# A change to a kernel

A Trainium2 kernel in raw Bass. Each change is traced through the code before it is run; then its result is given, and at the end why.

## The inputs

From the reference program:

~~~python
kernel_name = 'mk_vit_tower_cls_d1_tok_img256_r4_d1f86f'
~~~

The reference program's inputs, by name, type and shape:

~~~text
x: float32 [64, 64, 64, 1]
cls_tok: float32 [1, 1, 64]
L0_tok_p_w: float32 [3, 32]
L0_tok_p_b: float32 [32]
L0_tok_fw1: float32 [4, 32, 32, 12, 12, 2]
L0_tok_fw2: float32 [4, 32, 32, 12, 12, 2]
L0_tok_w_w: float32 [4, 32, 32]
L0_tok_w_b: float32 [4, 32]
L0_tok_bn_g: float32 [4, 32]
L0_tok_bn_b: float32 [4, 32]
L0_tok_q_w: float32 [32, 1]
L0_tok_q_b: float32 [1]
L0_attn_kln_weight: float32 [8, 1, 8]
L0_attn_kln_bias: float32 [8, 1, 8]
L0_attn_vln_weight: float32 [8, 1, 8]
L0_attn_vln_bias: float32 [8, 1, 8]
L0_ffn_router_w: float32 [8, 64]
L0_ffn_w1: float32 [8, 64, 64]
L0_ffn_b1: float32 [8, 64]
L0_ffn_w2: float32 [8, 64, 64]
L0_ffn_b2: float32 [8, 64]
~~~

## The kernel

This version passes the check below. Parts that the changes do not touch are left out, as marked.

~~~python
import numpy as np
import concourse.bass as bass
from concourse import mybir
from contextlib import ExitStack
BATCH, SIDE, CHANNELS, LAYERS = 64, 64, 32, 4
KX_HALF, KY = 12, 12
KX = 2 * KX_HALF
POSITIONS = SIDE * SIDE
QUAD = 4
QUADS = BATCH // QUAD
PAIRS = QUADS // 2
FEATURE_ROWS = 3
BN_EPS = 1e-5
HEADS, HEAD_DIM = 8, 8
DIM = HEADS * HEAD_DIM
EXPERTS = 8
TOKENS = SIDE + 1
LN_EPS = 1e-5
SLOTS = BATCH // 2 + 1
# ... lines 20 to 49 left out
def shape_tables():
# ... lines 51 to 55 left out
    ident = np.eye(128, dtype=np.float32)
# ... lines 57 to 59 left out
    heads = (head[:, None] == head[None, :]).astype(np.float32) / np.float32(TOKENS)
    heads = np.concatenate([heads, heads])
# ... lines 62 to 65 left out
def tower_kernel(nc, images, p_rows, p_cols, mode_w, conv_w, layer_cols, q_cols, cls_tok, head_rows,
# ... lines 67 to 70 left out
    AX = mybir.AxisListType
    raw_d = nc.dram_tensor("raw_maps", [LAYERS, QUADS, 128, POSITIONS], fp32, kind="Internal").ap()
    mixed_d = nc.dram_tensor("mixed_modes", [2 * KX, KY // 2, CHANNELS, 2 * BATCH], fp32, kind="Internal").ap()
    half_d = nc.dram_tensor("half_inverse", [KY * 2, 4, 16, BATCH * CHANNELS], fp32, kind="Internal").ap()
    tok_d = nc.dram_tensor("token_maps", [BATCH, 8, 512], fp32, kind="Internal").ap()
    ctx = ExitStack()
    with ctx:
        def sem(name):
# ... lines 79 to 92 stand in the diff
        at_part = take(2 * 48 * CHANNELS)
        at_w = take(2 * KX * 64)
        at_w2 = take(KX * 64)
        at_img = take(POSITIONS)
        at_half = take(2 * 2048)
        vin = [view(at_in + s * POSITIONS, POSITIONS) for s in range(2)]
        vmap = [view(at_map + s * POSITIONS, POSITIONS) for s in range(2)]
        modes = view(at_modes, KX * KY * BATCH).rearrange("p (y x b) -> p y x b", y=KY, x=KX)
        part = [view(at_part + s * 48 * CHANNELS, 48 * CHANNELS).rearrange("p (k c) -> p k c", c=CHANNELS)
# ... lines 102 to 120 left out
        ident, average, image_of = masks[:, 0:128], masks[:, 128:256], masks[:, 256:288]
        head_mask, falling = masks[:, 288:352], masks[:, 352:360]
# ... lines 123 to 136 left out
        qbias = view(take(1), 1)
        eps_col = view(take(1), 1)
        hrow = [view(at_map + s * 1024, 1024) for s in range(2)]
        tables_in = sem("tables_in")
        zeroed = sem("zeroed")
        grids_in = sem("grids_in")
        layer_in = sem("layer_in")
        t_ready = sem("t_ready")
        t_prod = sem("t_prod")
        e_copied = sems("e_copied")
        ld = [sems("ld_a"), sems("ld_b")]
        relu_done = sem("relu_done")
        transposed = sem("transposed")
        dft_full = sem("dft_full")
        part_a, part_v = sem("part_a"), sem("part_v")
        xs_full = sem("xs_full")
        modes_a, modes_v = sem("modes_a"), sem("modes_v")
        w_in = sems("w_in", 4)
        signed = sem("signed")
# ... lines 156 to 167 left out
        bn_v, bn_p, bn_s = sem("bn_v"), sem("bn_p"), sem("bn_s")
        bn_ready = sem("bn_ready")
        vchain = sem("vchain")
        proj_full, proj_ev, proj_st = sems("proj_full"), sems("proj_ev"), sems("proj_st")
        passed = sem("passed")
        from_one = [dft_full, xs_full, modes_a, modes_v, *out_ev, *stat_done, *map_st, *proj_ev, *proj_st]
        def past(n):
            return n + 1
        at_tail = at_small - 4 * SLOTS - 3 * SLOTS * HEADS
# ... lines 177 to 205 stand in the diff
        ln_sum, ln_root = sem("ln_sum"), sem("ln_root")
        n1_ready, kv_ready = sem("n1_ready"), sem("kv_ready")
# ... lines 208 to 223 stand in the diff
        def wait_full(eng, k):
# ... lines 225 to 352 stand in the diff
                    begin(k)
                    for c in range(0, n, 512):
                        w = min(512, n - c)
                        last = nc.tensor.matmul(ps[:, bank(k) + c // 512, 0:w], pick[0:24, 128 * p:128 * p + 128],
                                                combt[0:24, at + c:at + c + w], start=True, stop=True)
# ... lines 358 to 427 stand in the diff
            fall = falling.unsqueeze(1).broadcast_to([128, SLOTS, EXPERTS])
            logits = ps[:, bank(J_LOG), 0:SLOTS * EXPERTS]
            link(nc.vector.reduce_max(s1, e3(logits), AX.X))
            nc.vector.tensor_tensor(e3(g1), e3(logits), wide(s1), ALU.subtract).then_inc(job_ev[J_LOG % 2], 1)
            wait_evacuated(dve, J_LOG)
            dve.wait_ge(exp_out, 1)
            link(nc.vector.reduce_sum(s1, e3(g2), AX.X))
# ... lines 435 to 442 stand in the diff
            link(nc.vector.tensor_tensor(first, key, wide(s2), ALU.is_equal))
            link(nc.vector.scalar_tensor_tensor(out=other, in0=first, scalar=-2.0, in1=e3(g1), op0=ALU.mult,
                                                op1=ALU.add))
            link(nc.vector.reduce_max(s3, other, AX.X))
            link(nc.vector.tensor_tensor(flag, other, wide(s3), ALU.is_equal))
            link(nc.vector.tensor_tensor(key, flag, fall, ALU.mult))
            link(nc.vector.reduce_max(s2, key, AX.X))
# ... lines 450 to 454 left out
            link(nc.vector.reciprocal(s2, s4))
            link(nc.vector.tensor_tensor(flag, key, wide(s2), ALU.mult))
            def three(value, rest, half, outs):
                link(nc.vector.tensor_copy(half, value))
                link(nc.vector.tensor_copy(outs[0], half))
                link(nc.vector.tensor_tensor(rest, value, half, ALU.subtract))
                link(nc.vector.tensor_copy(half, rest))
# ... lines 462 to 470 stand in the diff
                    wait_full(dve, k)
# ... lines 472 to 481 stand in the diff
        def raw_half(l, q, h):
            if isinstance(l, int) and isinstance(q, int):
                return raw_d[l, q, :, 2048 * h:2048 * h + 2048]
            return raw_d[bass.ds(l, 1), bass.ds(q, 1), :, 2048 * h:2048 * h + 2048].rearrange("a b p n -> (a b p) n")
        def half(tile, h):
            return tile[:, 2048 * h:2048 * h + 2048]
        def y_step(l, q):
# ... lines 489 to 500 left out
        def _(sp):
            for s in from_one:
                sp.sem_inc(s, 1)
            for dst, src in ((img[0:BATCH, :], images), (fy.rearrange("p h n -> p (h n)"), fy_d), (fx, fx_d),
                             (ix[0:96, :], ix_d), (iy[0:96, :], iy_d), (masks, masks_d), (qcols, q_cols),
                             (pcol[0:32, :], p_cols), (p0, p_rows[0:1, :].broadcast_to([128, 32]))):
                sp.dma_start(dst, src).then_inc(tables_in, 16)
            sp.wait_ge(zeroed, 4)
            sp.dma_start(img[BATCH:BATCH + FEATURE_ROWS, :], grids_d).then_inc(grids_in, 16)
            sp.dma_start(prow[BATCH:BATCH + FEATURE_ROWS, :], p_rows[1:4, :]).then_inc(grids_in, 16)
            def layer_tables(l):
                for j in range(QUAD):
                    src = conv_w[l] if isinstance(l, int) else \
                        conv_w[bass.ds(l, 1), :, :].rearrange("a c o -> (a c) o")
                    sp.dma_start(wbd[32 * j:32 * j + 32, 32 * j:32 * j + 32], src).then_inc(layer_in, 16)
                src = layer_cols[l] if isinstance(l, int) else \
                    layer_cols[bass.ds(l, 1), :, :].rearrange("a p n -> (a p) n")
                sp.dma_start(lcols, src).then_inc(layer_in, 16)
            def weights(l, ky):
                src = mode_w[l, ky] if isinstance(l, int) else \
# ... lines 521 to 523 left out
            def mix(l):
# ... lines 525 to 540 left out
                sp.wait_ge(dft_full, past(2 * y_step(l, QUADS)))
                apart(sp)
                weights(l, 3)
                for p in range(KY // 2):
# ... lines 545 to 547 left out
                    for m in range(2):
                        for ri in range(2):
                            k = ri * KX + m * KX_HALF
                            sp.dma_start(mixed_d[k:k + KX_HALF, p, :, :].rearrange("k o n -> o k n"),
                                         view(at_map + POSITIONS + p % 2 * 1536, 1536)
                                         [64 * m + 32 * ri:64 * m + 32 * ri + 32]
                                         .rearrange("o (k n) -> o k n", n=2 * BATCH)).then_inc(mix_st[p % 2], 16)
# ... lines 555 to 564 left out
            def g_load(q, s):
                for x in range(4):
                    src = half_d[:, x, :, bass.ds(q * 128, 128)]
                    sp.dma_start(gtile[s][24 * x:24 * x + 24], src).then_inc(g_in[s], 16)
            def input_load(l, q, s, h):
                sp.dma_start(half(vin[s], h), raw_half(l - 1, q, h)).then_inc(ld[s][h], 16)
            def output_pass(l, first):
# ... lines 572 to 578 left out
                def steps(it, more):
                    for s in range(2):
                        q = 2 * it + s
                        for h in range(2):
                            if more:
                                sp.wait_ge(out_full[h], QUADS * l + q + 1)
# ... lines 585 to 590 left out
                            sp.wait_ge(out_ev[h], past(QUADS * l + q + 1))
# ... lines 592 to 595 left out
            def spectrum_pass(l):
                for s in range(2):
                    sp.wait_ge(map_st[s], past(32 * PAIRS * l))
# ... lines 599 to 608 left out
                sp.wait_ge(transposed, y_step(l, QUADS - 2) + 1)
# ... lines 610 to 612 left out
                sp.wait_ge(transposed, y_step(l, QUADS - 1) + 1)
# ... lines 614 to 620 left out
                spectrum_pass(l)
                layer_tables(l)
                mix(l)
                output_pass(l, False)
            for s in range(2):
                sp.wait_ge(map_st[s], past(32 * PAIRS * LAYERS))
# ... lines 627 to 646 stand in the diff
            def part_evac(l, q, s, c):
                for h in range(2):
                    act.wait_ge(dft_full, past(2 * c + h + 1))
                    if h == 0 and not isinstance(c, int):
                        act.wait_ge(xs_full, past(x_step(l, q) - 1))
                    for ri in range(2):
                        src = ps[0:64, 2 * h:2 * h + 2, 0:384].rearrange("p b (c n) -> p n b c", c=4)
# ... lines 654 to 657 left out
            def modes_evac(q, s, c):
                act.wait_ge(xs_full, past(c + 1))
                for j in range(2):
                    for ri in range(2):
                        src = ps[32 * j:32 * j + 32, 4 + 2 * s:6 + 2 * s, 0:288]\
                            .rearrange("p h (y r x) -> p h y r x", y=6, r=2)[:, :, :, ri, :]
                        dst = modes[32 * ri:32 * ri + 32, :, :, bass.ds(QUAD * q + j, 1)]\
# ... lines 665 to 688 left out
            def map_evac(l, it, s, h):
                act.wait_ge(out_full[h], QUADS * l + 2 * it + s + 1)
                if h == 0:
                    act.wait_ge(map_st[s], past(32 * (PAIRS * l + it)))
                    act.wait_ge(stat_done[s], past(PAIRS * l + it))
                nc.scalar.copy(half(vmap[s], h).rearrange("p (b n) -> p b n", b=4), ps[:, 4 * h:4 * h + 4, :])\
                    .then_inc(out_ev[h], 1)
            def norm_root(l):
                act.wait_ge(bn_p, 2 * l + 2)
                nc.scalar.activation(tiny[:, 3:4], ps[:, 1, 0:1], ACT.Sqrt, bias=eps_col).then_inc(bn_s, 1)
            act.wait_ge(zeroed, 5)
            part_evac(0, 0, 0, 0)
            act.wait_ge(xs_full, past(1))
            nc.scalar.copy(spect[:, 0:288], ps[:, 4, 0:288]).then_inc(modes_a, 1)
# ... lines 703 to 711 left out
            with act.Fori(1, LAYERS) as l:
                act.wait_ge(bn_ready, l)
# ... lines 714 to 740 left out
                        if not last or n < 4:
                            relu(2 * l - 1, it + n // 4, n % 4 // 2, n % 2)
                with act.Fori(0, PAIRS - 1) as it:
                    output(l, it, False)
                output(l, PAIRS - 1, True)
                norm_root(l)
# ... lines 747 to 758 stand in the diff
            def y_transform(l, q, s, c):
                pe.wait_ge(transposed, c + 1)
                blocks = vmap[s].rearrange("p (h d m) -> p h d m", h=2, d=16)
                for h in range(2):
                    if not isinstance(c, int):
                        pe.wait_ge(part_a, 2 * c + h - 1)
# ... lines 765 to 770 left out
            def x_transform(l, q, s, c, x):
                pe.wait_ge(part_a, 2 * c + 2)
                pe.wait_ge(part_v, 2 * c + 2)
                if not isinstance(x, int):
                    pe.wait_ge(modes_a, past(x - 1))
                    pe.wait_ge(modes_v, past(x - 1))
# ... lines 777 to 781 left out
            def mix(l):
                pe.wait_ge(modes_a, past(x_step(l, QUADS)))
                pe.wait_ge(modes_v, past(x_step(l, QUADS)))
                for what, n in MIX_ORDER:
# ... lines 786 to 797 left out
                    else:
                        pe.wait_ge(kx_in[n % 2], 32 * (RING // 2 * l + n // 2 + 1))
                        rows = kxin[n % 2][0:96].rearrange("k (o e b) -> k e b o", e=2, b=BATCH)
# ... lines 801 to 807 left out
            def map_out(l, it, s, stationary, source, ready):
                for h in range(2):
                    ready(h)
                    pe.wait_ge(out_ev[h], past(QUADS * l + 2 * it + s))
# ... lines 812 to 819 left out
                    if h == 0:
                        pe.wait_ge(g_in[s], 64 * (PAIRS * l + it + 1))
# ... lines 822 to 826 left out
            def norm_sums(l):
                for h in range(2):
                    pe.wait_ge(out_ev[h], past(QUADS * (l + 1)))
# ... lines 830 to 842 left out
            pe.wait_ge(modes_a, past(1))
            pe.wait_ge(modes_v, past(1))
            with pe.Fori(0, PAIRS) as it:
                for s in range(2):
                    pe.wait_ge(e_copied[s], it + 1)
                    pe.wait_ge(modes_a, past(2 * it + s))
# ... lines 849 to 892 left out
        def _(dve):
            links = [0]
            def link(ins):
                links[0] += 1
                ins.then_inc(vchain, 1)
                dve.wait_ge(vchain, links[0])
            def part_evac(l, q, s, c):
                for h in range(2):
# ... lines 901 to 903 left out
                    for ri in range(2):
                        src = ps[64:128, 2 * h:2 * h + 2, 0:384].rearrange("p b (c n) -> p n b c", c=4)
# ... lines 906 to 909 left out
            def modes_evac(q, s, c):
                dve.wait_ge(xs_full, past(c + 1))
                for j in range(2, 4):
                    for ri in range(2):
                        src = ps[32 * j:32 * j + 32, 4 + 2 * s:6 + 2 * s, 0:288]\
                            .rearrange("p h (y r x) -> p h y r x", y=6, r=2)[:, :, :, ri, :]
                        dst = modes[32 * ri:32 * ri + 32, :, :, bass.ds(QUAD * q + j, 1)]\
# ... lines 917 to 1064 left out
def laid_out(x, cls_tok, L0_tok_p_w, L0_tok_p_b, L0_tok_fw1, L0_tok_fw2, L0_tok_w_w, L0_tok_w_b, L0_tok_bn_g,
# ... lines 1066 to 1073 left out
    cols = np.stack([a(L0_tok_w_b), a(L0_tok_bn_g), a(L0_tok_bn_b)], axis=2)
# ... lines 1075 to 1101 left out
~~~

## The check

Each version is built for the chip and then run in the instruction-level simulator with its race detector on. The run must end, and the outputs must be finite and agree with the reference within bounds. A version can fail by a data race, a semaphore race, a deadlock, NaN or inf, wrong values, a read of memory that it has not written, or a refusal by the build. The simulator fills memory that was never written with NaN and refuses most reads of bytes that still belong to an earlier tile.

## Change 1, to the kernel above

~~~diff
--- before.py
+++ after.py
@@ -79,14 +79,21 @@
             return ctx.enter_context(nc.semaphore(name))
         def sems(name, n=2):
             return [sem(f"{name}{i}") for i in range(n)]
-        arena = ctx.enter_context(nc.sbuf_tensor("arena", [128, 53000], fp32))
+        with nc.sbuf_tensor("inputs", [128, 2 * POSITIONS], fp32) as inputs:
+            pass
+        PARTS_R = SLOTS * 128 + 2 * 512 + 2 * EXPERTS
+        parts_r = ctx.enter_context(nc.sbuf_tensor("parts_r", [128, PARTS_R], mybir.dt.float32r))
+        ctx.enter_context(nc.sbuf_tensor("rest_of_inputs", [128, 2 * POSITIONS - PARTS_R], fp32))
+        arena = ctx.enter_context(nc.sbuf_tensor("arena", [128, 53000 - 2 * POSITIONS], fp32))
         ps = ctx.enter_context(nc.psum_tensor("ps", [128, 8, 512], fp32))
         top = [0]
         def take(n):
             top[0] += n
             return top[0] - n
         def view(at, n):
-            return arena[:, at:at + n]
+            if at + n <= 2 * POSITIONS:
+                return inputs[:, at:at + n]
+            return arena[:, at - 2 * POSITIONS:at - 2 * POSITIONS + n]
         at_in = take(2 * POSITIONS)
         at_map = take(2 * POSITIONS)
         at_modes = take(KX * KY * BATCH)
@@ -177,29 +184,40 @@
         COLS = SLOTS * DIM
         MAPS = (BATCH // 2) * DIM
         TCOLS = SLOTS * 128
-        top[0] = 0
         tok = lambda n=COLS: view(take(n), n)
         as_slots = lambda t: t.rearrange("p (s d) -> p s d", d=DIM)
         as_heads = lambda t: t.rearrange("p (g d) -> p g d", d=HEAD_DIM)
-        h0, n1, dev, sq, kk, vk, hsum, h1, n2 = (tok() for _ in range(9))
+        bf16, fp32r = mybir.dt.bfloat16, mybir.dt.float32r
+        top[0] = at_map + 2048
+        h0, n1, dev, sq, kk, vk, hsum = (tok() for _ in range(7))
         n1t = view(take(TCOLS), TCOLS)
-        kvm = view(take(4096), 4096)
-        hid = [view(take(TCOLS), TCOLS) for _ in range(EXPERTS // 2)]
-        clsrow = hid[0][:, 0:4096]
+        hid = [n1t] + [view(take(TCOLS), TCOLS) for _ in range(EXPERTS // 2 - 1)]
         hrows = view(take(256), 256)
         router = view(take(EXPERTS), EXPERTS)
         w1 = view(take(512), 512)
         w2 = view(take(256), 256).rearrange("p (e d) -> p e d", d=DIM)
         b1 = view(take(4), 4)
         b2 = view(take(DIM), DIM)
-        clso = view(take(DIM), DIM)
-        bf16 = mybir.dt.bfloat16
         combt = view(take(TCOLS // 2), TCOLS // 2).bitcast(bf16)
         picks = view(take(512), 512)
         pick = view(take(256), 256).bitcast(bf16)
         b2p = [view(take(DIM // 2), DIM // 2).bitcast(bf16) for _ in range(3)]
         assert top[0] <= at_tail
-        comb3 = kk[:, 1320:2112].rearrange("p (s e) -> p s e", e=24)
+        h1, n2 = kk, vk
+        at_kk = at_map + 2048 + 4 * COLS
+        outt = view(at_kk, 2048 + 128)
+        top[0] = 0
+        def take_r(n):
+            at = take(n)
+            return parts_r[:, at:at + n]
+        n2r = take_r(TCOLS)
+        w1h, w1l, rth, rtl = take_r(512), take_r(512), take_r(EXPERTS), take_r(EXPERTS)
+        assert top[0] == PARTS_R
+        kvm = hid[1][:, 0:4096]
+        kvc = view(take(DIM), DIM)
+        clst = view(take(DIM), DIM)
+        assert top[0] <= at_map
+        comb3 = h0[:, 1320:2112].rearrange("p (s e) -> p s e", e=24)
         s1, s2, s3, s4 = (view(at_tail + SLOTS * i, SLOTS) for i in range(4))
         g1, g2, g3 = (view(at_tail + 4 * SLOTS + SLOTS * HEADS * i, SLOTS * HEADS) for i in range(3))
         tok_in = sem("tok_in")
@@ -208,16 +226,21 @@
         n2_ready = sem("n2_ready")
         job_full = sems("job_full")
         job_ev = sems("job_ev")
-        cls_in = sem("cls_in")
+        tok_st = sem("tok_st")
+        n2_high = sem("n2_high")
+        parted = sem("parted")
         exp_out = sem("exp_out")
         split_ready = sem("split_ready")
         out_ready = sem("out_ready")
         stored = sem("stored")
-        (J_N1T, J_N1T2, J_N1C, J_KV, J_KV2, J_CLS, J_CLS2, J_ATT, J_N2T, J_N2T2, J_N2C, J_LOG) = range(12)
-        J_UP = 12
-        J_CT = J_UP + 12
-        J_BC = J_CT + 3
+        (J_N1T, J_N1T2, J_N1C, J_KVC, J_KV, J_KV2, J_ATT, J_ATT2, J_CLS, J_CLST, J_N2T, J_N2T2, J_N2C, J_LOG,
+         J_UP) = range(15)
+        J_CT = J_UP + 9
+        J_BC = J_CT + 6
         J_OUT = J_BC + 12
+        def up_job(p, i):
+            return J_UP + 3 * p + i + (3 if p == 3 else 0)
+        QUARTER = BATCH // 8
         PARTS = ((0, 2048), (2048, 2048), (4096, 128))
         def bank(k):
             return 4 * (k % 2)
@@ -225,128 +248,166 @@
             eng.wait_ge(job_full[k % 2], k // 2 + 1)
         def wait_evacuated(eng, k):
             eng.wait_ge(job_ev[k % 2], k // 2 + 1)
-        def sync_tokens(sp):
-            for s in range(2):
-                sp.wait_ge(proj_st[s], past(64 * PAIRS))
-            sp.dma_start(as_slots(h0)[:, 0:BATCH // 2, :],
-                         tok_d.rearrange("(s e) r (u y) -> (e r u) s y", e=2, y=DIM)).then_inc(tok_in, 16)
+        def sync_constants(sp):
             sp.dma_start(as_slots(h0)[:, BATCH // 2, :], cls_tok.broadcast_to([128, DIM])).then_inc(tok_in, 16)
             sp.dma_start(hrows.rearrange("p (a d) -> p a d", a=4),
                          head_rows.unsqueeze(0).broadcast_to([128, 4, DIM])).then_inc(tok_in, 16)
-            sp.dma_start(router[0:64], router_t).then_inc(tok_in, 16)
-            sp.dma_start(w1[0:64].rearrange("p (e f) -> p e f", e=EXPERTS), w1_t).then_inc(tok_in, 16)
+            for i in range(2):
+                rows = slice(64 * i, 64 * i + 64)
+                sp.dma_start(router[rows], router_t).then_inc(tok_in, 16)
+                sp.dma_start(w1[rows].rearrange("p (e f) -> p e f", e=EXPERTS), w1_t).then_inc(tok_in, 16)
             sp.dma_start(w2, w2_rows).then_inc(tok_in, 16)
             sp.dma_start(b1, b1_cols).then_inc(tok_in, 16)
             sp.dma_start(picks[0:24], picks_d).then_inc(tok_in, 16)
             for i in range(3):
                 sp.dma_start(b2[8 * i:8 * i + 8], b2_rows).then_inc(tok_in, 16)
-            wait_evacuated(sp, J_CLS)
-            wait_evacuated(sp, J_CLS2)
-            for e in range(2):
-                sp.dma_start(clso[e:BATCH:2], clsrow[0:1, 2048 * e:2048 * e + 2048]
-                             .rearrange("a (b d) -> a b d", d=DIM)).then_inc(cls_in, 16)
-            sp.wait_ge(out_ready, 2)
+        def quarter_load(sp, c):
+            for s in range(2):
+                sp.wait_ge(proj_st[s], past(64 * 2 * (c + 1)))
+            sp.dma_start(as_slots(h0)[:, QUARTER * c:QUARTER * c + QUARTER, :],
+                         tok_d[16 * c:16 * c + 16].rearrange("(s e) r (u y) -> (e r u) s y", e=2, y=DIM))\
+              .then_inc(tok_st, 16)
+        def sync_tokens(sp):
             o = as_slots(dev)
-            for e in range(2):
-                sp.dma_start(out[e:BATCH:2, 1:TOKENS, :].rearrange("s t d -> t s d"),
-                             o[64 * e:64 * e + 64, 0:BATCH // 2, :]).then_inc(stored, 16)
+            for i in range(2):
+                sp.wait_ge(out_ready, i + 1)
+                for e in range(2):
+                    sp.dma_start(out[32 * i + e:32 * i + 32:2, 1:TOKENS, :].rearrange("s t d -> t s d"),
+                                 o[64 * e:64 * e + 64, 16 * i:16 * i + 16, :]).then_inc(stored, 16)
+            sp.wait_ge(out_ready, 3)
             sp.dma_start(out[:, 0, :], o[0:BATCH, BATCH // 2, :]).then_inc(stored, 16)
-            sp.wait_ge(stored, 48)
+            sp.wait_ge(stored, 80)
+        def spans(a, n):
+            return slice(a, a + n), slice(HEADS * a, HEADS * (a + n))
+        def first_roots(act, a, n, which):
+            step = 2 * (0 if a == BATCH // 2 else 1 + a // QUARTER) + which + 1
+            sl, hd = spans(a, n)
+            act.wait_ge(ln_sum, step)
+            if which == 0:
+                nc.scalar.activation(s3[:, sl], s2[:, sl], ACT.Sqrt, bias=eps_col, scale=1.0 / DIM)\
+                    .then_inc(ln_root, 1)
+            else:
+                nc.scalar.activation(g3[:, hd], g2[:, hd], ACT.Sqrt, bias=0.0, scale=1.0 / (HEAD_DIM - 1))\
+                    .then_inc(ln_root, 1)
         def scalar_tokens(act):
-            def root(k, dst, src, scale, bias):
-                act.wait_ge(ln_sum, k)
-                nc.scalar.activation(dst, src, ACT.Sqrt, bias=bias, scale=scale).then_inc(ln_root, 1)
             def evac(k, dst, rows, width):
                 wait_full(act, k)
                 src = ps[0:rows, bank(k):bank(k) + 4, :].rearrange("p b n -> p (b n)")[:, 0:width]
-                nc.scalar.copy(dst, src).then_inc(job_ev[k % 2], 1)
-            root(1, s3, s2, 1.0 / DIM, eps_col)
+                return nc.scalar.copy(dst, src)
+            def last_root(i, a, n):
+                act.wait_ge(ln_sum, 11 + i)
+                nc.scalar.activation(s3[:, a:a + n], s2[:, a:a + n], ACT.Sqrt, bias=eps_col, scale=1.0 / DIM)\
+                    .then_inc(ln_root, 1)
             for k, (at, n) in zip((J_N1T, J_N1T2, J_N1C), PARTS):
-                evac(k, n1t[0:64, at:at + n], 64, n)
-            root(2, g3, g2, 1.0 / (HEAD_DIM - 1), 0.0)
-            for k, at in ((J_CLS, 0), (J_CLS2, 2048)):
-                evac(k, clsrow[0:1, at:at + 2048], 1, 2048)
-            root(3, s3, s2, 1.0 / DIM, eps_col)
+                evac(k, n1t[0:64, at:at + n], 64, n).then_inc(job_ev[k % 2], 1)
+            last_root(0, 0, 16)
+            evac(J_CLS, clst[0:64], 64, BATCH).then_inc(job_ev[J_CLS % 2], 1)
+            last_root(1, 16, 17)
             for k, (at, n) in zip((J_N2T, J_N2T2, J_N2C), PARTS):
-                evac(k, n1t[0:64, at:at + n], 64, n)
+                evac(k, n2r[:, at:at + n], 128, n).then_inc(n2_high, 1)
             wait_evacuated(act, J_LOG)
             nc.scalar.activation(g2, g1, ACT.Exp).then_inc(exp_out, 1)
-            for p in range(EXPERTS // 2):
+            def gelu(p):
                 for i, (at, n) in enumerate(PARTS):
-                    k = J_UP + 3 * p + i
+                    k = up_job(p, i)
                     wait_full(act, k)
                     src = ps[:, bank(k):bank(k) + 4, :].rearrange("p b n -> p (b n)")[:, 0:n]
                     nc.scalar.activation(hid[p][:, at:at + n], src, ACT.Gelu, bias=b1[:, p:p + 1])\
                         .then_inc(job_ev[k % 2], 1)
+            for p in range(EXPERTS // 2 - 1):
+                gelu(p)
             for i, (at, n) in enumerate(PARTS):
-                evac(J_CT + i, combt[0:24, at:at + n], 24, n)
+                evac(J_CT + i, combt[0:24, at:at + n], 24, n).then_inc(job_ev[(J_CT + i) % 2], 1)
+            gelu(EXPERTS // 2 - 1)
+            evac(J_OUT, outt[:, 0:2048], 128, 2048).then_inc(job_ev[J_OUT % 2], 1)
+            evac(J_OUT + 1, outt[0:64, 2048:2176], 64, 128).then_inc(job_ev[(J_OUT + 1) % 2], 1)
         def tensor_tokens(pe):
             def begin(k):
                 pe.wait_ge(job_ev[k % 2], k // 2)
             def cols(k, rows, width):
                 return ps[rows, bank(k):bank(k) + 4, :].rearrange("p b n -> p (b n)")[:, 0:width]
-            def turn(k, tiles, source, rows=slice(0, 64)):
+            def turn(k, tiles, source, rows):
                 begin(k)
                 for i, t in enumerate(tiles):
                     last = nc.tensor.transpose(cols(k, rows, 2048)[:, 128 * i:128 * i + 128], source[:, t, :],
                                                ident)
                 last.then_inc(job_full[k % 2], 1)
             groups = (range(0, 16), range(16, 32), range(32, 33))
+            low, high = slice(0, 64), slice(64, 128)
             for s in range(2):
                 pe.wait_ge(proj_ev[s], past(PAIRS))
-            pe.wait_ge(tok_in, 16 * 11)
-            pe.wait_ge(n1_ready, 1)
+            pe.wait_ge(tok_in, 16 * 12)
+            pe.wait_ge(n1_ready, 5)
             for k, tiles in zip((J_N1T, J_N1T2, J_N1C), groups):
-                turn(k, tiles, as_slots(n1))
-            pe.wait_ge(kv_ready, 1)
+                turn(k, tiles, as_slots(n1), low)
+            pe.wait_ge(kv_ready, 5)
             k3, v3 = as_slots(kk), as_slots(vk)
+            begin(J_KVC)
+            nc.tensor.matmul(cols(J_KVC, low, 64), k3[low, BATCH // 2, :], v3[low, BATCH // 2, :], start=True,
+                             stop=True).then_inc(job_full[J_KVC % 2], 1)
             for e, k in ((0, J_KV), (1, J_KV2)):
                 begin(k)
                 rows = slice(64 * e, 64 * e + 64)
                 for t in range(BATCH // 2):
-                    dst = cols(k, slice(0, 64), 2048)[:, 64 * t:64 * t + 64]
-                    nc.tensor.matmul(dst, k3[rows, t, :], v3[rows, t, :], start=True, stop=False)
-                    last = nc.tensor.matmul(dst, k3[rows, BATCH // 2, :], v3[rows, BATCH // 2, :],
-                                            start=False, stop=True)
+                    last = nc.tensor.matmul(cols(k, low, 2048)[:, 64 * t:64 * t + 64], k3[rows, t, :],
+                                            v3[rows, t, :], start=True, stop=True)
                 last.then_inc(job_full[k % 2], 1)
+            wait_evacuated(pe, J_KV)
             wait_evacuated(pe, J_KV2)
-            for k, at in ((J_CLS, 0), (J_CLS2, 2048)):
+            for k, tiles in ((J_ATT, groups[0]), (J_ATT2, groups[1])):
                 begin(k)
-                for c in range(4):
-                    last = nc.tensor.matmul(ps[0:1, bank(k) + c, :], n1t[0:64, 4096:4097],
-                                            kvm[0:64, at + 512 * c:at + 512 * c + 512], start=True, stop=True)
+                for i, t in enumerate(tiles):
+                    for e in range(2):
+                        last = nc.tensor.matmul(cols(k, slice(64 * e, 64 * e + 64), 2048)[:, 64 * i:64 * i + 64],
+                                                n1t[0:64, 128 * t + 64 * e:128 * t + 64 * e + 64],
+                                                kvm[0:64, 2048 * e + 64 * t:2048 * e + 64 * t + 64],
+                                                start=True, stop=True)
                 last.then_inc(job_full[k % 2], 1)
-            begin(J_ATT)
+            begin(J_CLS)
             for b in range(BATCH):
-                t, e = b // 2, b % 2
-                last = nc.tensor.matmul(cols(J_ATT, slice(64 * e, 64 * e + 64), 2048)[:, 64 * t:64 * t + 64],
-                                        n1t[0:64, 128 * t + 64 * e:128 * t + 64 * e + 64],
-                                        kvm[0:64, 2048 * e + 64 * t:2048 * e + 64 * t + 64], start=True, stop=True)
-            last.then_inc(job_full[J_ATT % 2], 1)
-            pe.wait_ge(n2_ready, 1)
-            for k, tiles in zip((J_N2T, J_N2T2, J_N2C), groups):
-                turn(k, tiles, as_slots(n2))
+                at = 2048 * (b % 2) + 64 * (b // 2)
+                last = nc.tensor.matmul(cols(J_CLS, low, 64)[:, b:b + 1], kvm[0:64, at:at + 64],
+                                        n1t[0:64, 4096:4097], start=True, stop=True)
+            last.then_inc(job_full[J_CLS % 2], 1)
+            wait_evacuated(pe, J_CLS)
+            begin(J_CLST)
+            nc.tensor.transpose(cols(J_CLST, low, 64), clst[0:64], ident[0:64, 0:64])\
+                .then_inc(job_full[J_CLST % 2], 1)
+            for i, (k, tiles) in enumerate(zip((J_N2T, J_N2T2, J_N2C), groups)):
+                pe.wait_ge(n2_ready, min(i, 1) + 1)
+                begin(k)
+                for j, t in enumerate(tiles):
+                    for rows in (low, high):
+                        last = nc.tensor.matmul(cols(k, rows, 2048)[:, 128 * j:128 * j + 128], as_slots(n2)[:, t, :],
+                                                ident, start=True, stop=True)
+                last.then_inc(job_full[k % 2], 1)
             wait_evacuated(pe, J_N2C)
             wait_evacuated(pe, J_N2T2)
+            pe.wait_ge(parted, 4)
             begin(J_LOG)
             for t in range(SLOTS):
-                last = nc.tensor.matmul(cols(J_LOG, slice(0, 128), 264)[:, 8 * t:8 * t + 8],
-                                        n1t[0:64, 128 * t:128 * t + 128], router[0:64, :], start=True, stop=True)
+                for i, part in enumerate((rth, rtl)):
+                    last = nc.tensor.matmul(cols(J_LOG, slice(0, 128), 264)[:, 8 * t:8 * t + 8],
+                                            n2r[:, 128 * t:128 * t + 128], part, start=(i == 0), stop=(i == 1))
             last.then_inc(job_full[J_LOG % 2], 1)
-            for p in range(EXPERTS // 2):
+            def up(p):
                 for i, (at, n) in enumerate(PARTS):
-                    k = J_UP + 3 * p + i
+                    k = up_job(p, i)
                     begin(k)
-                    for c in range(0, n, 512):
-                        w = min(512, n - c)
-                        last = nc.tensor.matmul(ps[:, bank(k) + c // 512, 0:w], w1[0:64, 128 * p:128 * p + 128],
-                                                n1t[0:64, at + c:at + c + w], start=True, stop=True)
+                    for j, part in enumerate((w1h, w1l)):
+                        for c in range(0, n, 512):
+                            w = min(512, n - c)
+                            last = nc.tensor.matmul(ps[:, bank(k) + c // 512, 0:w], part[:, 128 * p:128 * p + 128],
+                                                    n2r[:, at + c:at + c + w], start=(j == 0), stop=(j == 1))
                     last.then_inc(job_full[k % 2], 1)
+            for p in range(EXPERTS // 2 - 1):
+                up(p)
             pe.wait_ge(split_ready, 1)
             for i, tiles in enumerate(groups):
-                turn(J_CT + i, tiles, comb3, rows=slice(0, 24))
-            wait_evacuated(pe, J_CT + 1)
-            wait_evacuated(pe, J_CT + 2)
+                turn(J_CT + i, tiles, comb3, slice(0, 24))
+            up(EXPERTS // 2 - 1)
+            for i in range(3):
+                wait_evacuated(pe, J_CT + i)
             for p in range(EXPERTS // 2):
                 for i, (at, n) in enumerate(PARTS):
                     k = J_BC + 3 * p + i
@@ -358,70 +419,120 @@
                     last.then_inc(job_full[k % 2], 1)
             wait_evacuated(pe, J_BC + 11)
             wait_evacuated(pe, J_BC + 10)
-            for k, tiles in ((J_OUT, range(32)), (J_OUT + 1, range(32, 33))):
+            for k, width, parts in ((J_OUT, 512, PARTS[0:2]), (J_OUT + 1, 128, PARTS[2:3])):
                 begin(k)
-                for i, t in enumerate(tiles):
-                    dst = cols(k, slice(0, 128), 2048)[:, 64 * i:64 * i + 64]
-                    for p in range(EXPERTS // 2):
-                        nc.tensor.matmul(dst, hid[p][:, 128 * t:128 * t + 128], w2[:, p, :], start=(p == 0),
-                                         stop=False)
-                    for i3 in range(3):
-                        last = nc.tensor.matmul(dst, combt[0:24, 128 * t:128 * t + 128], b2p[i3][0:24, :],
-                                                start=False, stop=(i3 == 2))
+                steps = [(w2[:, p, :], hid[p][:]) for p in range(EXPERTS // 2)]
+                steps += [(b2p[i3][0:24, :], combt[0:24]) for i3 in range(3)]
+                for j, (weights, tokens) in enumerate(steps):
+                    for c in range(parts[0][1] // width):
+                        for i, (at, n) in enumerate(parts):
+                            last = nc.tensor.matmul(ps[64 * i:64 * i + 64, bank(k) + c, 0:width], weights,
+                                                    tokens[:, at + width * c:at + width * c + width],
+                                                    start=(j == 0), stop=(j == len(steps) - 1))
                 last.then_inc(job_full[k % 2], 1)
+            begin(J_OUT + 2)
+            for c in range(16):
+                last = nc.tensor.transpose(cols(J_OUT + 2, slice(0, 128), 2048)[:, 128 * c:128 * c + 128],
+                                           outt[:, 128 * c:128 * c + 128], ident)
+            last.then_inc(job_full[(J_OUT + 2) % 2], 1)
+            begin(J_OUT + 3)
+            nc.tensor.transpose(cols(J_OUT + 3, slice(0, 128), 64), outt[0:64, 2048:2176], ident[0:64, 0:64])\
+                .then_inc(job_full[(J_OUT + 3) % 2], 1)
+        def vector_first_norms(dve, link, a, n, k):
+            sl, hd = spans(a, n)
+            at = slice(DIM * a, DIM * (a + n))
+            x3, d3, q3 = (as_slots(t)[:, sl, :] for t in (h0, dev, sq))
+            wide = lambda t: t[:, sl].unsqueeze(2).broadcast_to([128, n, DIM])
+            link(nc.vector.reduce_sum(s1[:, sl], x3, AX.X))
+            link(nc.vector.tensor_scalar(s4[:, sl], s1[:, sl], 1.0 / DIM, None, ALU.mult))
+            link(nc.vector.tensor_tensor(d3, x3, wide(s4), ALU.subtract))
+            link(nc.vector.tensor_tensor(sq[:, at], dev[:, at], dev[:, at], ALU.mult))
+            nc.vector.reduce_sum(s2[:, sl], q3, AX.X).then_inc(ln_sum, 1)
+            dve.wait_ge(ln_root, k)
+            link(nc.vector.reciprocal(s4[:, sl], s3[:, sl]))
+            link(nc.vector.tensor_tensor(as_slots(n1)[:, sl, :], d3, wide(s4), ALU.mult))
+            nc.vector.tensor_tensor(hsum[:, at], h0[:, at], n1[:, at], ALU.add).then_inc(n1_ready, 1)
+            n3, d3, q3 = (as_heads(t)[:, hd, :] for t in (n1, dev, sq))
+            wide = lambda t: t[:, hd].unsqueeze(2).broadcast_to([128, n * HEADS, HEAD_DIM])
+            link(nc.vector.reduce_sum(g1[:, hd], n3, AX.X))
+            link(nc.vector.tensor_scalar(g2[:, hd], g1[:, hd], 1.0 / HEAD_DIM, None, ALU.mult))
+            link(nc.vector.tensor_tensor(d3, n3, wide(g2), ALU.subtract))
+            link(nc.vector.tensor_tensor(sq[:, at], dev[:, at], dev[:, at], ALU.mult))
+            nc.vector.reduce_sum(g2[:, hd], q3, AX.X).then_inc(ln_sum, 1)
+            dve.wait_ge(ln_root, k + 1)
+            link(nc.vector.tensor_scalar(g1[:, hd], g3[:, hd], LN_EPS, None, ALU.add))
+            link(nc.vector.reciprocal(g2[:, hd], g1[:, hd]))
+            link(nc.vector.tensor_tensor(q3, d3, wide(g2), ALU.mult))
+            row = lambda i: hrows[:, 64 * i:64 * i + 64].unsqueeze(1).broadcast_to([128, n, DIM])
+            k3, v3, q3 = (as_slots(t)[:, sl, :] for t in (kk, vk, sq))
+            link(nc.vector.tensor_tensor(k3, q3, row(0), ALU.mult))
+            nc.vector.tensor_tensor(v3, q3, row(2), ALU.mult)
+            link(nc.vector.tensor_tensor(k3, k3, row(1), ALU.add))
+            last = nc.vector.tensor_tensor(v3, v3, row(3), ALU.add)
+            if a == BATCH // 2:
+                link(last)
+                last = nc.vector.tensor_scalar(vk[:, MAPS:COLS], vk[:, MAPS:COLS], 1.0 / 64, None, ALU.mult)
+            last.then_inc(kv_ready, 1)
         def vector_chain(dve, links):
             def link(ins):
                 links[0] += 1
                 ins.then_inc(vchain, 1)
                 dve.wait_ge(vchain, links[0])
-            def layer_norm(src, dst, k):
-                x3, d3 = as_slots(src), as_slots(dev)
-                wide = lambda t: t.unsqueeze(2).broadcast_to([128, SLOTS, DIM])
-                link(nc.vector.reduce_sum(s1, x3, AX.X))
-                link(nc.vector.tensor_scalar(s4, s1, 1.0 / DIM, None, ALU.mult))
-                link(nc.vector.tensor_tensor(d3, x3, wide(s4), ALU.subtract))
-                link(nc.vector.tensor_tensor(sq, dev, dev, ALU.mult))
-                nc.vector.reduce_sum(s2, as_slots(sq), AX.X).then_inc(ln_sum, 1)
-                dve.wait_ge(ln_root, k)
-                link(nc.vector.reciprocal(s4, s3))
-                link(nc.vector.tensor_tensor(as_slots(dst), d3, wide(s4), ALU.mult))
-            dve.wait_ge(tok_in, 16 * 11)
-            layer_norm(h0, n1, 1)
-            nc.vector.tensor_tensor(hsum, h0, n1, ALU.add).then_inc(n1_ready, 1)
-            n3, d3 = as_heads(n1), as_heads(dev)
-            wide = lambda t: t.unsqueeze(2).broadcast_to([128, SLOTS * HEADS, HEAD_DIM])
-            link(nc.vector.reduce_sum(g1, n3, AX.X))
-            link(nc.vector.tensor_scalar(g2, g1, 1.0 / HEAD_DIM, None, ALU.mult))
-            link(nc.vector.tensor_tensor(d3, n3, wide(g2), ALU.subtract))
-            link(nc.vector.tensor_tensor(sq, dev, dev, ALU.mult))
-            nc.vector.reduce_sum(g2, as_heads(sq), AX.X).then_inc(ln_sum, 1)
-            dve.wait_ge(ln_root, 2)
-            link(nc.vector.tensor_scalar(g1, g3, LN_EPS, None, ALU.add))
-            link(nc.vector.reciprocal(g2, g1))
-            link(nc.vector.tensor_tensor(as_heads(sq), d3, wide(g2), ALU.mult))
-            row = lambda i: hrows[:, 64 * i:64 * i + 64].unsqueeze(1).broadcast_to([128, SLOTS, DIM])
-            link(nc.vector.tensor_tensor(as_slots(kk), as_slots(sq), row(0), ALU.mult))
-            link(nc.vector.tensor_tensor(as_slots(kk), as_slots(kk), row(1), ALU.add))
-            link(nc.vector.tensor_tensor(as_slots(vk), as_slots(sq), row(2), ALU.mult))
-            link(nc.vector.tensor_tensor(as_slots(vk), as_slots(vk), row(3), ALU.add))
-            nc.vector.tensor_scalar(vk[:, MAPS:COLS], vk[:, MAPS:COLS], 1.0 / 64, None, ALU.mult)\
-                .then_inc(kv_ready, 1)
+            dve.wait_ge(tok_in, 16 * 12)
+            vector_first_norms(dve, link, BATCH // 2, 1, 1)
+            for c in range(4):
+                dve.wait_ge(tok_st, 16 * (c + 1))
+                vector_first_norms(dve, link, QUARTER * c, QUARTER, 3 + 2 * c)
+            for s in range(2):
+                dve.wait_ge(proj_full[s], PAIRS)
+                dve.wait_ge(proj_st[s], past(64 * PAIRS))
+            for whole, high, low in ((w1, w1h, w1l), (router, rth, rtl)):
+                nc.vector.tensor_copy(high, whole).then_inc(parted, 1)
+                dve.wait_ge(parted, 1 if whole is w1 else 3)
+                nc.vector.tensor_tensor(low, whole, high.bitcast(fp32), ALU.subtract).then_inc(parted, 1)
+            heads = lambda n: head_mask[0:64].unsqueeze(1).broadcast_to([64, n, DIM])
+            wait_full(dve, J_KVC)
+            link(nc.vector.tensor_tensor(kvc[0:64], ps[0:64, bank(J_KVC), 0:64], head_mask[0:64], ALU.mult))
+            dve.sem_inc(job_ev[J_KVC % 2], 1)
             for k, at in ((J_KV, 0), (J_KV2, 2048)):
                 wait_full(dve, k)
                 src = ps[0:64, bank(k):bank(k) + 4, :].rearrange("p b (i d) -> p (b i) d", d=DIM)
-                nc.vector.tensor_tensor(kvm[0:64, at:at + 2048].rearrange("p (i d) -> p i d", d=DIM), src,
-                                        head_mask[0:64].unsqueeze(1).broadcast_to([64, 32, DIM]), ALU.mult)\
+                dst = kvm[0:64, at:at + 2048].rearrange("p (i d) -> p i d", d=DIM)
+                link(nc.vector.tensor_tensor(dst, src, heads(32), ALU.mult))
+                nc.vector.tensor_tensor(dst, dst, kvc[0:64].unsqueeze(1).broadcast_to([64, 32, DIM]), ALU.add)\
                     .then_inc(job_ev[k % 2], 1)
-            wait_full(dve, J_ATT)
+            def last_norm(i, a, n):
+                x3, d3, q3 = (as_slots(t)[:, a:a + n, :] for t in (h1, dev, sq))
+                at = slice(DIM * a, DIM * (a + n))
+                wide = lambda t: t[:, a:a + n].unsqueeze(2).broadcast_to([128, n, DIM])
+                link(nc.vector.reduce_sum(s1[:, a:a + n], x3, AX.X))
+                link(nc.vector.tensor_scalar(s4[:, a:a + n], s1[:, a:a + n], 1.0 / DIM, None, ALU.mult))
+                link(nc.vector.tensor_tensor(d3, x3, wide(s4), ALU.subtract))
+                link(nc.vector.tensor_tensor(sq[:, at], dev[:, at], dev[:, at], ALU.mult))
+                nc.vector.reduce_sum(s2[:, a:a + n], q3, AX.X).then_inc(ln_sum, 1)
+                dve.wait_ge(ln_root, 11 + i)
+                link(nc.vector.reciprocal(s4[:, a:a + n], s3[:, a:a + n]))
+                nc.vector.tensor_tensor(as_slots(n2)[:, a:a + n, :], d3, wide(s4), ALU.mult).then_inc(n2_ready, 1)
+            def attended(k, at):
+                wait_full(dve, k)
+                nc.vector.tensor_tensor(h1[:, at:at + 1024], ps[:, bank(k):bank(k) + 2, :]
+                                        .rearrange("p b n -> p (b n)"), hsum[:, at:at + 1024], ALU.add)\
+                    .then_inc(job_ev[k % 2], 1)
+                wait_evacuated(dve, k)
+            attended(J_ATT, 0)
+            last_norm(0, 0, 16)
+            attended(J_ATT2, 1024)
             link(nc.vector.tensor_copy(h1[:, MAPS:COLS], hsum[:, MAPS:COLS]))
-            nc.vector.tensor_tensor(h1[:, 0:MAPS], ps[:, bank(J_ATT):bank(J_ATT) + 4, :]
-                                    .rearrange("p b n -> p (b n)"), hsum[:, 0:MAPS], ALU.add)\
-                .then_inc(job_ev[J_ATT % 2], 1)
-            wait_evacuated(dve, J_ATT)
-            dve.wait_ge(cls_in, 32)
-            link(nc.vector.tensor_tensor(h1[0:BATCH, MAPS:COLS], hsum[0:BATCH, MAPS:COLS], clso[0:BATCH], ALU.add))
-            layer_norm(h1, n2, 3)
-            nc.vector.tensor_tensor(hsum, h1, n2, ALU.add).then_inc(n2_ready, 1)
+            wait_full(dve, J_CLST)
+            nc.vector.tensor_tensor(h1[0:BATCH, MAPS:COLS], hsum[0:BATCH, MAPS:COLS], ps[0:64, bank(J_CLST), 0:64],
+                                    ALU.add).then_inc(job_ev[J_CLST % 2], 1)
+            wait_evacuated(dve, J_CLST)
+            last_norm(1, 16, 17)
+            for i, (k, (at, n)) in enumerate(zip((J_N2T, J_N2T2, J_N2C), PARTS)):
+                dve.wait_ge(n2_high, i + 1)
+                src = ps[64:128, bank(k):bank(k) + 4, :].rearrange("p b n -> p (b n)")[:, 0:n]
+                nc.vector.tensor_tensor(n2r[64:128, at:at + n], src, n2r[64:128, at:at + n].bitcast(fp32),
+                                        ALU.subtract).then_inc(job_ev[k % 2], 1)
             wait_full(dve, J_LOG)
             e3 = lambda t: t.rearrange("p (s e) -> p s e", e=EXPERTS)
             wide = lambda t: t.unsqueeze(2).broadcast_to([128, SLOTS, EXPERTS])
@@ -435,8 +546,8 @@
             link(nc.vector.reciprocal(s2, s1))
             link(nc.vector.tensor_tensor(e3(g1), e3(g2), wide(s2), ALU.mult))
             link(nc.vector.reduce_max(s1, e3(g1), AX.X))
-            first, other, key = e3(kk[:, 0:264]), e3(kk[:, 264:528]), e3(kk[:, 528:792])
-            second, flag = e3(kk[:, 792:1056]), e3(kk[:, 1056:1320])
+            first, other, key = e3(h0[:, 0:264]), e3(h0[:, 264:528]), e3(h0[:, 528:792])
+            second, flag = e3(h0[:, 792:1056]), e3(h0[:, 1056:1320])
             link(nc.vector.tensor_tensor(flag, e3(g1), wide(s1), ALU.is_equal))
             link(nc.vector.tensor_tensor(key, flag, fall, ALU.mult))
             link(nc.vector.reduce_max(s2, key, AX.X))
@@ -462,9 +573,10 @@
                 link(nc.vector.tensor_copy(outs[1], half))
                 link(nc.vector.tensor_tensor(rest, rest, half, ALU.subtract))
                 link(nc.vector.tensor_copy(outs[2], rest))
-            three(flag, key, e3(vk[:, 0:132].bitcast(bf16)), [comb3[:, :, 8 * i:8 * i + 8] for i in range(3)])
-            three(b2[0:24], vk[0:24, 132:196], vk[0:24, 196:228].bitcast(bf16), [t[0:24] for t in b2p])
+            three(flag, key, e3(n1[:, 0:132].bitcast(bf16)), [comb3[:, :, 8 * i:8 * i + 8] for i in range(3)])
+            three(b2[0:24], n1[0:24, 132:196], n1[0:24, 196:228].bitcast(bf16), [t[0:24] for t in b2p])
             nc.vector.tensor_copy(pick[0:24], picks[0:24]).then_inc(split_ready, 1)
+            nc.vector.tensor_tensor(hsum, h1, n2, ALU.add).then_inc(n2_ready, 1)
             for p in range(EXPERTS // 2):
                 for i, (at, n) in enumerate(PARTS):
                     k = J_BC + 3 * p + i
@@ -472,10 +584,16 @@
                     src = ps[:, bank(k):bank(k) + 4, :].rearrange("p b n -> p (b n)")[:, 0:n]
                     nc.vector.tensor_tensor(hid[p][:, at:at + n], hid[p][:, at:at + n], src, ALU.mult)\
                         .then_inc(job_ev[k % 2], 1)
-            for k, (at, n) in ((J_OUT, (0, MAPS)), (J_OUT + 1, (MAPS, DIM))):
-                wait_full(dve, k)
-                src = ps[:, bank(k):bank(k) + 4, :].rearrange("p b n -> p (b n)")[:, 0:n]
-                nc.vector.tensor_tensor(dev[:, at:at + n], src, hsum[:, at:at + n], ALU.add).then_inc(out_ready, 1)
+            dve.wait_ge(n2_ready, 3)
+            wait_full(dve, J_OUT + 2)
+            turned = ps[:, bank(J_OUT + 2):bank(J_OUT + 2) + 4, :].rearrange("p b (t h d) -> p h (b t) d", h=2, d=DIM)
+            for i in range(2):
+                here = slice(1024 * i, 1024 * i + 1024)
+                nc.vector.tensor_tensor(as_slots(dev[:, here]), turned[:, i], as_slots(hsum[:, here]), ALU.add)\
+                    .then_inc(out_ready, 1)
+            wait_full(dve, J_OUT + 3)
+            nc.vector.tensor_tensor(dev[:, MAPS:COLS], ps[:, bank(J_OUT + 3), 0:64], hsum[:, MAPS:COLS], ALU.add)\
+                .then_inc(out_ready, 1)
         block = ctx.enter_context(nc.Block())
         def apart(eng):
             eng.sem_inc(passed, 1)
@@ -627,20 +745,22 @@
             for s in range(2):
                 for h in range(2):
                     input_load(LAYERS, s, s, h)
-            def project(it, more):
-                for s in range(2):
-                    if more:
-                        sp.wait_ge(proj_full[s], it + 1)
-                        for h in range(2):
-                            input_load(LAYERS, 2 * it + s + 2, s, h)
-                    sp.wait_ge(proj_ev[s], past(it + 1))
-                    for c in range(4):
-                        dst = tok_d[bass.ds((2 * it + s) * QUAD, QUAD), c:c + 5:4, :]
-                        sp.dma_start(dst, hrow[s][32 * c:32 * c + QUAD].rearrange("j (r n) -> j r n", r=2))\
-                          .then_inc(proj_st[s], 16)
-            with sp.Fori(0, PAIRS - 1) as it:
-                project(it, True)
-            project(PAIRS - 1, False)
+            sp.wait_ge(bn_ready, LAYERS)
+            sync_constants(sp)
+            for q in range(QUADS):
+                s, it = q % 2, q // 2
+                if q + 2 < QUADS:
+                    sp.wait_ge(proj_full[s], it + 1)
+                    for h in range(2):
+                        input_load(LAYERS, q + 2, s, h)
+                sp.wait_ge(proj_ev[s], past(it + 1))
+                for c in range(4):
+                    dst = tok_d[QUAD * q:QUAD * q + QUAD, c:c + 5:4, :]
+                    sp.dma_start(dst, hrow[s][32 * c:32 * c + QUAD].rearrange("j (r n) -> j r n", r=2))\
+                      .then_inc(proj_st[s], 16)
+                if q % 4 == 0 and q:
+                    quarter_load(sp, q // 4 - 1)
+            quarter_load(sp, 3)
             sync_tokens(sp)
         @block.scalar
         def _(act):
@@ -747,12 +867,19 @@
             act.wait_ge(bn_v, 3 * LAYERS + 2)
             for s in range(2):
                 act.wait_ge(map_st[s], past(32 * PAIRS * LAYERS))
-            with act.Fori(0, PAIRS) as it:
-                for s in range(2):
-                    act.wait_ge(proj_full[s], it + 1)
-                    act.wait_ge(proj_st[s], past(64 * it))
-                    nc.scalar.activation(hrow[s].rearrange("p (r n) -> p r n", r=2), ps[:, 2 * s:2 * s + 2, :],
-                                         ACT.Identity, bias=qbias).then_inc(proj_ev[s], 1)
+            for q in range(QUADS):
+                s, it = q % 2, q // 2
+                act.wait_ge(proj_full[s], it + 1)
+                act.wait_ge(proj_st[s], past(64 * it))
+                nc.scalar.activation(hrow[s].rearrange("p (r n) -> p r n", r=2), ps[:, 2 * s:2 * s + 2, :],
+                                     ACT.Identity, bias=qbias).then_inc(proj_ev[s], 1)
+                if q == 1:
+                    first_roots(act, BATCH // 2, 1, 0)
+                    first_roots(act, BATCH // 2, 1, 1)
+                if q >= 4 and q % 2:
+                    first_roots(act, QUARTER * (q // 4 - 1), QUARTER, q // 2 % 2)
+            for k in range(2):
+                first_roots(act, QUARTER * 3, QUARTER, k)
             scalar_tokens(act)
         @block.tensor
         def _(pe):
~~~

### Trace

1. Hunks in order.
 - Allocation: `inputs` (8192 columns) is opened and closed. `parts_r` (float32r, 5264), `rest_of_inputs` (2928) and a shorter `arena` follow, and `view` is split at 8192.
 - Token buffers start at `at_map + 2048`. `h1, n2` become `kk, vk`; `kvm` is in `hid[1]`, `hid[0]` is `n1t`, and `outt` lies over `kk`/`vk`.
 - Jobs are renumbered; new semaphores are `tok_st`, `n2_high` and `parted`.
 - Sync: constants load early, then four quarter loads, then split stores.
 - Scalar: roots are interleaved with projection, with new evacuations.
 - Tensor: KVC, split ATT, CLS as columns, float32r LOG/UP, transposed OUT.
 - Vector: norms by quarter, splits of `w1`/`router`, late `hsum`.
 - Projection loops on Sync and Scalar are unrolled.

2. Space. PARTS_R = 4224+1024+16 = 5264, and 5264+2928 = 8192, so `arena` lands where column 8192 was. `kvc` and `clst` sit at 5264 and 5328, outside `parts_r`. Tokens: 10240 + 7·2112 = 25024; `n1t` to 29248; three `hid` to 41920; small tables to 45996. The old layout reached 48364 under the same assert, so the assert holds. A printed view crossing 8192 would be misplaced; `vin`, `vmap` and `hrow` do not cross. Left-out lines cannot be checked for direct `arena` use.

3. Early constants: do they overwrite live data? `sync_constants` writes `h0`'s class slot (in `vmap[1]`) and 41920 to 45996 (weights and `img`). Sync has passed `map_st` past 32·PAIRS·LAYERS and `sp.wait_ge(bn_ready, LAYERS)`. Images, weights and modes belong to earlier stages. Whether `bn_ready` reaches 4, and what lies just below `at_small` where `s1`..`g3` are now written during projection, stands in left-out lines. `bn_v` at `3 * LAYERS + 2` suggests one norm per layer. Increments on `tok_in`: 1+1+4+1+1+1+3 = 12, matching both waits.

4. Could `proj_st` be met by the wrong stores? At q=4, Sync issues its own store on `proj_st[0]` before `quarter_load(0)` waits past(128). That store followed `proj_ev[0]` past(3), and Scalar's evacuation there first waited `proj_st[0]` past(128). The threshold had already been crossed by q=0 and q=2. `proj_st[1]` has only q=1 and q=3 issued. At q=8 and q=12 the same pattern repeats, and the last load follows all 512 increments.

5. Can two quarter loads share `tok_st` in flight? Partial counts of 16 can mix, as the Trainium skill warns for two DMAs on one semaphore. `quarter_load(1)` comes after Scalar's q=8 evacuation. Scalar did the quarter 0 roots at q=5 and q=7, needing `ln_sum` 3 and 4, so Vector had passed `tok_st` 16. Quarter 2 at q=12 follows the roots at q=9 and q=11. Quarter 3 follows the q=15 evacuation, after the q=13 root with `ln_sum` 7, hence after `tok_st` 48. Only one load is ever outstanding against an unpassed wait.

6. Deadlock in interleaved roots. At q=1 Scalar waits `ln_sum` 1 and 2, needing only constants, issued before the loop. At q=5 it needs quarter 0, which Sync issues at q=4, needing Scalar's q=4 evacuation, already done. Steps: class slot 1,2; quarter c 3+2c and 4+2c; last norms 11,12. Vector waits match. No printed line puts Vector in the projection loop; it must reach the token chain before Scalar's q=1 wait is met.

7. Norm by slices. The unlinked `nc.vector.tensor_tensor(v3, q3, row(2), ALU.mult)` is read by the later `v3` add. Between them stands a linked `k3` add whose completion is awaited. The Trainium skill calls the Vector queue strict FIFO and says an intervening Vector op removes the stale read. `n1_ready` and `kv_ready` each reach 5.

8. Job numbers: N1 0–2, KVC 3, KV 4–5, ATT 6–7, CLS 8, CLST 9, N2 10–12, LOG 13, UP 14–22, CT 23–25, UP(3) 26–28, BC 29–40, OUT 41–44. Begin checks: job 9 needs `job_ev[1]` 4 (1,3,5,7); 13 needs 6; 29 needs 14; 42 needs 21; 43 needs 21 including 41; 44 needs 22. Each job has one evacuation increment, KVC's through `dve.sem_inc` after a link.

9. Attention. KVC sums 64 equal rows scaled by 1/64, masked, then added to the masked maps: the same sum as before. Scalar's last root 11 precedes CLS; Vector reaches `ln_sum` 11 after J_ATT alone, so no cycle forms. CLS column b uses `2048*(b%2)+64*(b//2)`; transposing puts image b on partition b. `h1` overwrites `kk` after both KV jobs are full.

10. Float32r parts. Scalar writes all 128 rows of `n2r`; Vector then writes the residual into 64–127 after `n2_high`, so the two PSUM reads of one bank are ordered. `w1` and `router` are loaded into both halves. `parted` waits 1 and 3, then 4 on Tensor. Overwriting `vin` follows `proj_full[s]` PAIRS. Both operands of LOG and UP are float32r and all their writers emit float32r. Accumulation runs start j=0, stop j=1 per bank; in LOG each eight-column pair finishes before the next start clears the bits.

11. Aliases. `hid[0]` overwrites `n1t`, last read by CLS. `hid[1]` overwrites `kvm`, last read by CLS. Routing scratch uses `h0`/`n1`, both dead. `outt` overwrites `h1` and the start of `n2`: does late `hsum` still need them? `hsum` precedes the BC products on Vector; OUT waits their evacuation, and Scalar waits OUT. Ordered.

12. Output. OUT puts half i on partitions 64i, separate quadrants, so the start flags do not disturb each other. Transposing block c gives half i at columns 64i, and `p h (b t) d` merges strides 512 and 128 cleanly. Slot 16i+c maps to image 32i+2c+e, as stored. `stored` = 4·16+16 = 80.

13. Weighing. No fault follows from printed lines. The riskiest access is the quarter load sharing `tok_st`, closed by Scalar's roots before later evacuations. Residual risk is the closed-tensor alias, `bn_ready` and tail memory during projection. The forecast is that it passes.

Verdict before the run: it passes the check (chance of passing: 77 in 100).

### Result

The version passed the check.

## Why change 1 passed

A near version failed with a semaphore race:

~~~text
SemaphoreRace: DVE (I-5017) waits for semaphore $161 tok_in >= 176, which can be met by SP (I-819) (incremented it to 16), SP (I-820) (incremented it to 32), SP (I-821) (incremented it to 48), SP (I-822) (incremented it to 64), SP (I-823) (incremented it to 80), SP (I-824) (incremented it to 96), SP (I-825) (incremented it to 112), SP (I-826) (incremented it to 128), SP (I-827) (incremented it to 144), SP (I-828) (incremented it to 160), SP (I-829) (incremented it to 176) and also by SP (I-820) (incremented it to 32), SP (I-821) (incremented it to 48), SP (I-822) (incremented it to 64), SP (I-823) (incremented it to 80), SP (I-824) (incremented it to 96), SP (I-825) (incremented it to 112),  [cut]
~~~

From that version to this one:

~~~diff
--- before.py
+++ after.py
@@ -337,5 +337,5 @@
             for s in range(2):
                 pe.wait_ge(proj_ev[s], past(PAIRS))
-            pe.wait_ge(tok_in, 16 * 11)
+            pe.wait_ge(tok_in, 16 * 12)
             pe.wait_ge(n1_ready, 5)
             for k, tiles in zip((J_N1T, J_N1T2, J_N1C), groups):
@@ -479,5 +479,5 @@
                 ins.then_inc(vchain, 1)
                 dve.wait_ge(vchain, links[0])
-            dve.wait_ge(tok_in, 16 * 11)
+            dve.wait_ge(tok_in, 16 * 12)
             vector_first_norms(dve, link, BATCH // 2, 1, 1)
             for c in range(4):
~~~

Splitting the constant loads from the map load changed the number of DMAs on `tok_in`. The old `sync_tokens` issued eleven: map, class token, `hrows`, `router`, `w1`, `w2`, `b1`, `picks` and three `b2`. `sync_constants` drops the map, which now increments `tok_st`, but loads `router` and `w1` twice, once per half of the partitions. That makes 1+1+2+2+1+1+1+3 = 12 increments of 16, or 192.

The passing version waits `dve.wait_ge(tok_in, 16 * 12)` on Vector and the same value on Tensor, so each wait needs every load. The near version kept `16 * 11`, or 176. Its message says that Vector's wait for 176 can be met by SP I-819 to I-829, and also by a set starting at I-820: with twelve loads, eleven suffice and which one is missing is open. The list is cut, and the id of the twelfth is not printed. The message names only the Vector wait; the Tensor wait had the same short value and likely the same fault.

The rule behind the refusal comes from the message: different increments can meet one wait. The Trainium skill's DMA page agrees: completion is not in issue order, and two DMAs in flight that share a semaphore can fill each other's count. What the short wait would do on a chip is not run.

The trace in hindsight. Step 3 decided it by recounting `tok_in` as 12 and matching both waits.

False in step 3: constants write "41920 to 45996"; the last DMA target, `picks`, ends at 45644, and `combt` (43020 to 45132), `pick` and `b2p` are not written by `sync_constants`. False in step 8: "Each job has one evacuation increment"; jobs 43 and 44 increment only `out_ready`, and no later `begin` needs theirs.

Step 13 ranked `tok_st` riskiest, while the near run failed at `tok_in`. Steps 2, 3, 6 and 13 left direct `arena` use, `bn_ready`, tail memory, Vector's arrival and the closed-tensor alias open. The pass settles those for the simulator.

To carry over. When DMAs that share a semaphore are split, duplicated or moved to another semaphore, recount its increments and check that every wait on it counts each increment that is ordered neither after the wait nor after the increments it counts, because a count short by one such DMA leaves open which load has landed.
